# Thinning the hand-written semaphore waits around the layer norms, the z spill ring and the shared post-stage PSUM bank

A Trainium2 kernel in raw Bass, reviewed for correctness before it was run.

## The reference

~~~python
import numpy as np
import jax
import jax.numpy as jnp
def _softmax(x, axis=-1):
    return jax.nn.softmax(x, axis=axis)
def _gelu(x):
    return jax.nn.gelu(x, approximate=True)
def _silu(x):
    return jax.nn.silu(x)
def _sigmoid(x):
    return jax.nn.sigmoid(x)
def _layernorm(x, axis=-1, eps=1e-05):
    m = jnp.mean(x, axis=axis, keepdims=True)
    v = jnp.var(x, axis=axis, keepdims=True)
    return (x - m) / jnp.sqrt(v + eps)
def _scatter_add(tgt, idx, src, axis=0):
    return tgt.at[idx].add(src)
def _segment_sum(src, seg, n):
    return jax.ops.segment_sum(src, seg, n)
kernel_name = 'mk_adj_preln_d2_adj_r2_bd4ff5'
def setup_inputs(seed: int=0):
    np.random.seed(seed)
    _w = jnp.asarray
    def _rec_inputs():
        import jax
        import jax.numpy as jnp
        _gk = jax.random.key(seed)
        x = -0.000125 + 0.9999 * jax.random.normal(jax.random.fold_in(_gk, 1), (16, 512, 128), jnp.float32)
        _a = jax.random.bernoulli(jax.random.fold_in(_gk, 2), 0.015625, (512, 512))
        _a = jnp.logical_or(_a, jnp.swapaxes(_a, -1, -2))
        _a = jnp.logical_or(_a, jnp.eye(512, dtype=bool))
        _af = _a.astype(jnp.float32)
        _af = _af * jax.random.uniform(jax.random.fold_in(_gk, 3), (512, 512), jnp.float32, 0.05, 0.000488281)
        adj = _af
        return (x, adj)
    x, adj = _rec_inputs()
    def _L0_gnn_setup():
        import jax, jax.numpy as jnp
        import numpy as np
        B, T, D, H = (64, 1024, 128, 128)
        MAX_SKIP = 4
        def _lstm_last(Wih, Whh, bih, bhh, xs):
            N, _, Hd = xs.shape
            bias = bih + bhh
            def step(carry, x_t):
                h, c = carry
                g = x_t @ Wih.T + h @ Whh.T + bias
                i, f, gg, o = jnp.split(g, 4, axis=-1)
                c = jax.nn.sigmoid(f) * c + jax.nn.sigmoid(i) * jnp.tanh(gg)
                h = jax.nn.sigmoid(o) * jnp.tanh(c)
                return ((h, c), None)
            init = (jnp.zeros((N, Hd), xs.dtype), jnp.zeros((N, Hd), xs.dtype))
            (h_last, _), _ = jax.lax.scan(step, init, jnp.swapaxes(xs, 0, 1))
            return h_last
        key = jax.random.key(seed)
        ks = jax.random.split(key, 8)
        s = 0.05
        x = jax.random.normal(ks[0], (B, T, D), jnp.float32)
        adj = jax.random.uniform(ks[1], (T, T), jnp.float32) / T
        Wg0 = jax.random.normal(ks[2], (D, H), jnp.float32) * s
        bg0 = jnp.zeros((H,), jnp.float32)
        Wg1 = jax.random.normal(ks[3], (H, H), jnp.float32) * s
        bg1 = jnp.zeros((H,), jnp.float32)
        Wih = jax.random.normal(ks[4], (MAX_SKIP, 4 * H, H), jnp.float32) * s
        Whh = jax.random.normal(ks[5], (MAX_SKIP, 4 * H, H), jnp.float32) * s
        bih = jax.random.normal(ks[6], (MAX_SKIP, 4 * H), jnp.float32) * s
        bhh = jax.random.normal(ks[7], (MAX_SKIP, 4 * H), jnp.float32) * s
        return dict(x=x, adj=adj, Wg0=Wg0, bg0=bg0, Wg1=Wg1, bg1=bg1, Wih=Wih, Whh=Whh, bih=bih, bhh=bhh)
    _L0_gnn_all = _L0_gnn_setup()
    _L0_gnn_in = {k: v for k, v in _L0_gnn_all.items() if k in ('Wg0', 'bg0', 'Wg1', 'bg1', 'Wih', 'Whh', 'bih', 'bhh')}
    del _L0_gnn_all
    def _L1_gnn_setup():
        import jax, jax.numpy as jnp
        import numpy as np
        EPS = 1e-05
        def _batchnorm(x, gamma, beta):
            mu = jnp.mean(x, axis=0)
            var = jnp.var(x, axis=0)
            return (x - mu) * jax.lax.rsqrt(var + EPS) * gamma + beta
        key = jax.random.key(seed)
        ks = jax.random.split(key, 4)
        b, n, d, h, o = (32, 1024, 128, 256, 128)
        features = jax.random.normal(ks[0], (b, n, d), dtype=jnp.float32)
        A = jax.random.uniform(ks[1], (n, n), dtype=jnp.float32)
        lim1 = float(np.sqrt(6.0 / (d + h)))
        W1 = jax.random.uniform(ks[2], (h, d), minval=-lim1, maxval=lim1, dtype=jnp.float32)
        b1 = jnp.zeros((h,), jnp.float32)
        lim2 = float(np.sqrt(6.0 / (h + o)))
        W2 = jax.random.uniform(ks[3], (o, h), minval=-lim2, maxval=lim2, dtype=jnp.float32)
        b2 = jnp.zeros((o,), jnp.float32)
        g1 = jnp.ones((h,), jnp.float32)
        be1 = jnp.zeros((h,), jnp.float32)
        g2 = jnp.ones((o,), jnp.float32)
        be2 = jnp.zeros((o,), jnp.float32)
        return {'features': features, 'A': A, 'W1': W1, 'b1': b1, 'g1': g1, 'be1': be1, 'W2': W2, 'b2': b2, 'g2': g2, 'be2': be2}
    _L1_gnn_all = _L1_gnn_setup()
    _L1_gnn_in = {k: v for k, v in _L1_gnn_all.items() if k in ('W1', 'b1', 'g1', 'be1', 'W2', 'b2', 'g2', 'be2')}
    del _L1_gnn_all
    return {'x': x, 'adj': adj, 'L0_gnn_Wg0': _L0_gnn_in['Wg0'], 'L0_gnn_bg0': _L0_gnn_in['bg0'], 'L0_gnn_Wg1': _L0_gnn_in['Wg1'], 'L0_gnn_bg1': _L0_gnn_in['bg1'], 'L0_gnn_Wih': _L0_gnn_in['Wih'], 'L0_gnn_Whh': _L0_gnn_in['Whh'], 'L0_gnn_bih': _L0_gnn_in['bih'], 'L0_gnn_bhh': _L0_gnn_in['bhh'], 'L1_gnn_W1': _L1_gnn_in['W1'], 'L1_gnn_b1': _L1_gnn_in['b1'], 'L1_gnn_g1': _L1_gnn_in['g1'], 'L1_gnn_be1': _L1_gnn_in['be1'], 'L1_gnn_W2': _L1_gnn_in['W2'], 'L1_gnn_b2': _L1_gnn_in['b2'], 'L1_gnn_g2': _L1_gnn_in['g2'], 'L1_gnn_be2': _L1_gnn_in['be2']}
def reference(x, adj, L0_gnn_Wg0, L0_gnn_bg0, L0_gnn_Wg1, L0_gnn_bg1, L0_gnn_Wih, L0_gnn_Whh, L0_gnn_bih, L0_gnn_bhh, L1_gnn_W1, L1_gnn_b1, L1_gnn_g1, L1_gnn_be1, L1_gnn_W2, L1_gnn_b2, L1_gnn_g2, L1_gnn_be2):
    import jax
    import jax.numpy as jnp
    def _L0_gnn_ref(x, adj, Wg0, bg0, Wg1, bg1, Wih, Whh, bih, bhh):
        import jax, jax.numpy as jnp
        import numpy as np
        B, T, D, H = (64, 1024, 128, 128)
        MAX_SKIP = 4
        def _lstm_last(Wih, Whh, bih, bhh, xs):
            N, _, Hd = xs.shape
            bias = bih + bhh
            def step(carry, x_t):
                h, c = carry
                g = x_t @ Wih.T + h @ Whh.T + bias
                i, f, gg, o = jnp.split(g, 4, axis=-1)
                c = jax.nn.sigmoid(f) * c + jax.nn.sigmoid(i) * jnp.tanh(gg)
                h = jax.nn.sigmoid(o) * jnp.tanh(c)
                return ((h, c), None)
            init = (jnp.zeros((N, Hd), xs.dtype), jnp.zeros((N, Hd), xs.dtype))
            (h_last, _), _ = jax.lax.scan(step, init, jnp.swapaxes(xs, 0, 1))
            return h_last
        h = jax.nn.relu(jnp.einsum('ts,bsh->bth', adj, x @ Wg0 + bg0))
        h = jax.nn.relu(jnp.einsum('ts,bsh->bth', adj, h @ Wg1 + bg1))
        Bv, Tv, Hd = h.shape
        for p in range(1, MAX_SKIP + 1):
            nw = Tv // p
            wins = h[:, :nw * p, :].reshape(Bv * nw, p, Hd)
            last = _lstm_last(Wih[p - 1], Whh[p - 1], bih[p - 1], bhh[p - 1], wins)
            idx = jnp.arange(nw) * p + (p - 1)
            h = h.at[:, idx, :].set(last.reshape(Bv, nw, Hd))
        return h
    def _L1_gnn_ref(features, A, W1, b1, g1, be1, W2, b2, g2, be2):
        import jax, jax.numpy as jnp
        import numpy as np
        EPS = 1e-05
        def _batchnorm(x, gamma, beta):
            mu = jnp.mean(x, axis=0)
            var = jnp.var(x, axis=0)
            return (x - mu) * jax.lax.rsqrt(var + EPS) * gamma + beta
        b, n, d = features.shape
        A_norm = A + jnp.eye(n, dtype=A.dtype)
        deg = jnp.sum(A_norm, axis=0) + jnp.sum(A_norm, axis=1) - jnp.diagonal(A_norm)
        dinv = jax.lax.rsqrt(deg)
        A_hat = A_norm * dinv[:, None] * dinv[None, :]
        agg = jnp.einsum('nm,bmd->bnd', A_hat, features)
        x = agg.reshape(-1, d)
        h = jax.nn.relu(_batchnorm(x @ W1.T + b1, g1, be1))
        out = h @ W2.T + b2
        out = _batchnorm(out, g2, be2)
        return out.reshape(b, n, -1)
    h = jnp.maximum(_layernorm(x, axis=-1), 0.0)
    x = x + _L0_gnn_ref(h, adj, L0_gnn_Wg0, L0_gnn_bg0, L0_gnn_Wg1, L0_gnn_bg1, L0_gnn_Wih, L0_gnn_Whh, L0_gnn_bih, L0_gnn_bhh)
    h = jnp.maximum(_layernorm(x, axis=-1), 0.0)
    x = x + _L1_gnn_ref(h, adj, L1_gnn_W1, L1_gnn_b1, L1_gnn_g1, L1_gnn_be1, L1_gnn_W2, L1_gnn_b2, L1_gnn_g2, L1_gnn_be2)
    return x
_drawn_inputs = setup_inputs
def setup_inputs(seed=0):
    import zlib
    import numpy as np
    out = dict(_drawn_inputs(seed))
    spreads = {'L0_gnn_bg0': (0.0, 0.8),
     'L0_gnn_bg1': (0.0, 0.8),
     'L1_gnn_b1': (0.0, 0.8),
     'L1_gnn_g1': (1.0, 0.2),
     'L1_gnn_be1': (0.0, 0.1),
     'L1_gnn_b2': (0.0, 0.8),
     'L1_gnn_g2': (1.0, 0.2),
     'L1_gnn_be2': (0.0, 0.1)}
    factors = {'L0_gnn_Wg0': 8.0, 'L0_gnn_Wg1': 8.0, 'L0_gnn_Wih': 6.272, 'L0_gnn_Whh': 8.0}
    for name, (base, spread) in spreads.items():
        noise = np.random.default_rng([zlib.crc32(name.encode()), seed]).standard_normal(out[name].shape)
        drawn = base * np.exp(spread * noise) if base else spread * noise
        out[name] = jnp.asarray(drawn.astype(out[name].dtype))
    for name, factor in factors.items():
        out[name] = (out[name] * factor).astype(out[name].dtype)
    return out
~~~

## The kernel before

This version passed the check below.

Parts that the change does not touch are left out, as marked.

~~~python
import concourse.bass as bass
from concourse import mybir
from contextlib import ExitStack
F32 = mybir.dt.float32
F32R = mybir.dt.float32r
ALU = mybir.AluOpType
ACT = mybir.ActivationFunctionType
AX = mybir.AxisListType
EPS = 1e-5
P = 128
CHUNKS = 4
T = CHUNKS * P
BATCHES = 16
PER_ROUND = 4
ROUNDS = BATCHES // PER_ROUND
HALVES = 2
MAX_SKIP = 4
CHAINS = 2
I_GATE, F_GATE, G_GATE, O_GATE = range(4)
STEPS = [(1, 0, 0, 1), (1, 0, 1, 1)] + [(p, s, 0, 2) for p in range(2, MAX_SKIP + 1) for s in range(p)]
TURNS = [(chain, *step) for step in STEPS for chain in range(CHAINS)]
N_TURNS = len(TURNS)
def gates_of(step):
    return (I_GATE, G_GATE, O_GATE) if step == 0 else (F_GATE, I_GATE, G_GATE, O_GATE)
GATES_BEFORE = [0]
for _t in TURNS:
    GATES_BEFORE.append(GATES_BEFORE[-1] + len(gates_of(_t[2])))
N_GATES = GATES_BEFORE[-1]
LATER_BEFORE = [0]
for _t in TURNS:
    LATER_BEFORE.append(LATER_BEFORE[-1] + (_t[2] > 0))
N_LATER = LATER_BEFORE[-1]
GATE_BANKS = 6
assert N_GATES % GATE_BANKS == 0
END_ORDER = list(range(BATCHES - PER_ROUND, BATCHES)) + list(range(BATCHES - PER_ROUND))
AGG0, LIN0, LIN1, AGG1 = range(4)
N_PRE = 4 * PER_ROUND
T_ORDER = [CHAINS * 0, 2, 1, 3]
T_AT = {b: j for j, b in enumerate(T_ORDER)}
PRE_AFTER = [[] for _ in range(N_TURNS)]
POST_AFTER = [[] for _ in range(N_TURNS)]
# ... lines 42 to 56 left out
def at(r, per_round, more):
    return r * per_round + more
def later(r, more):
    return not isinstance(r, int) or r > 0 or more > 0
def g_count(r, b):
    return 8 * (b // 2) + 7 + b % 2 if isinstance(r, int) and r == 0 else at(r, N_PRE, 4 * b + 4)
def build(nc, x, adj, Wg0, bg0, Wg1, bg1, Wih, Whh, bih, bhh, W1, b1, g1, be1, W2, b2, g2, be2, out):
    x_rows = x.rearrange("b (p c) d -> b p (c d)", c=CHUNKS)
    out_rows = out.rearrange("b (p c) d -> b p (c d)", c=CHUNKS)
    z_dram = nc.dram_tensor("z_spill", (BATCHES, P, HALVES * T), F32).ap()
    x1_dram = nc.dram_tensor("x1_spill", (BATCHES, P, T), F32).ap()
    whole = ExitStack()
    main = ExitStack()
    with whole:
        def sb(name, shape, dt=F32, ctx=whole):
            return ctx.enter_context(nc.sbuf_tensor(name, shape, dt))
        def pair(name, shape, ctx=whole):
            return [sb(f"{name}_{part}", shape, F32R, ctx) for part in ("hi", "lo")]
        def sem(name):
            return whole.enter_context(nc.semaphore(name))
# ... lines 77 to 135 left out
        gate_ps = [whole.enter_context(nc.psum_tensor(f"gate_ps{i}", [P, T], F32)) for i in range(GATE_BANKS)]
        pre_ps = whole.enter_context(nc.psum_tensor("pre_ps", [P, T], F32))
        post_ps = whole.enter_context(nc.psum_tensor("post_ps", [P, T], F32))
# ... lines 139 to 174 left out
        BANKS = ([("adj", c) for c in range(CHUNKS)] + [("vec", 0), ("rowsum", 0)]
                 + [("wih", p) for p in range(MAX_SKIP)] + [("whh", p) for p in range(MAX_SKIP - 1)] + [("wlin", 0)])
        BANK_AT = {kind_i: k for k, kind_i in enumerate(BANKS)}
        PROLOGUE = [("bank", k) for k in range(4)] + [("bank", 4), ("bank", 5)]
# ... lines 179 to 188 left out
        def z_end(b):
            return z_back[:, b, :] if b < BATCHES - PER_ROUND else z_ring[:, b - (BATCHES - PER_ROUND), :]
        def pre_parts(k, b, ps, i):
            if k == AGG0:
# ... lines 193 to 200 left out
        def _(pool):
            nc.gpsimd.memset(ident[:, :], 0.0).then_inc(consts_ready, 1)
            pool.wait_ge(consts_ready, 1)
            nc.gpsimd.affine_select(out=ident[:, :], in_=ident[:, :], compare_op=ALU.not_equal, fill=1.0,
                                    base=0, pattern=[[-1, P]], channel_multiplier=1).then_inc(consts_ready, 1)
            nc.gpsimd.memset(f32(ones_r[:, :]), 1.0)
            for tile, value in ((minus_half, -0.5), (minus_one, -1.0), (eps, EPS)):
                nc.gpsimd.memset(tile[:, :], value)
            nc.gpsimd.memset(f32(bg0_row[:, :]), 0.0)
            nc.gpsimd.memset(f32(bg1_row[:, :]), 0.0)
            nc.gpsimd.memset(f32(rowsum_row[:, :]), 0.0)
            nc.gpsimd.memset(ones_f[:, :], 1.0).then_inc(consts_ready, 1)
            def layer_norm(n, y, src, mv, ln, stats, ready, after):
                pool.wait_ge(stats, n + 1)
                for sem_, value in after:
                    pool.wait_ge(sem_, value)
                nc.gpsimd.tensor_tensor(ln[:, 0, :], mv[:, :, 1], eps[:, :], ALU.add)
                nc.gpsimd.tensor_tensor(ln[:, 2, :], mv[:, :, 0], minus_one[:, :], ALU.mult)
                nc.gpsimd.drain()
                nc.gpsimd.tensor_tensor(ln[:, 1, :], ln[:, 0, :], minus_half[:, :], ALU.pow)
                nc.gpsimd.drain()
                for c in range(CHUNKS):
                    last = nc.gpsimd.tensor_scalar(y[:, c * P:(c + 1) * P], src[:, c * P:(c + 1) * P],
                                                   ln[:, 2, c:c + 1], ln[:, 1, c:c + 1], ALU.add, ALU.mult)
                last.then_inc(ready, 1)
            def norm_pre(n, b):
                layer_norm(n, x_pre[:, b % 2, :], x_pre[:, b % 2, :], mv_pre, ln_pre,
                           pre_stats, pre_y, [])
            def norm_post(n, b):
                layer_norm(n, y_post, x1[:, b, :], mv_post, ln_post, post_stats, post_y,
                           [(post_nlo, n)] if not isinstance(n, int) or n > 0 else [])
            for kind, b in PROLOGUE:
                if kind == "norm":
                    norm_pre(b, b)
            def round_(r, pre, post):
                for n in range(N_TURNS):
                    if pre:
                        for kind, b in PRE_AFTER[n]:
                            if kind == "stats":
                                norm_pre(at(r, PER_ROUND, PER_ROUND + b), b)
                    if post:
                        for kind, b in POST_AFTER[n]:
                            if kind == "stats":
                                norm_post(at(r, PER_ROUND, b - PER_ROUND), b)
                    if isinstance(r, int) and r == 0 and n == 2:
                        pool.wait_ge(deg_ready, 1)
                        nc.gpsimd.tensor_tensor(dinv[:, :], deg[:, :], minus_half[:, :], ALU.pow)\
                            .then_inc(dinv_ready, 1)
            round_(0, True, False)
            with pool.Fori(1, ROUNDS - 1) as r:
                round_(r, True, True)
            round_(ROUNDS - 1, False, True)
            for b in range(PER_ROUND):
                norm_post((ROUNDS - 1) * PER_ROUND + b, b)
            def batch_norm(bn, var, rstd):
                nc.gpsimd.tensor_tensor(bn[:, 3, :], bn[:, 2, :], minus_half[:, 0:bn.shape[2]], ALU.pow)\
                    .then_inc(rstd, 1)
            pool.wait_ge(bn1_var, 1)
            batch_norm(bn1, bn1_var, bn1_rstd)
            pool.wait_ge(bn1_ready, 1)
            for k, b in enumerate(END_ORDER):
                if b < BATCHES - PER_ROUND:
                    pool.wait_ge(z_in[b], 16)
                zz = z_end(b)[:, T:2 * T]
                nc.gpsimd.tensor_scalar(zz, zz, bn1[:, 4, 1:2], bn1[:, 5, 1:2], ALU.mult, ALU.add)\
                    .then_inc(t_pool, 1)
            pool.wait_ge(bn2_var, 1)
            batch_norm(bn2, bn2_var, bn2_rstd)
            pool.wait_ge(bn2_ready, 1)
            for k, b in enumerate(END_ORDER):
                if k % 3 == 2:
                    zz = z_end(b)
                    nc.gpsimd.tensor_scalar(zz[:, T:2 * T], zz[:, 0:T], bn2[:, 4, 0:1], bn2[:, 5, 0:1],
                                            ALU.mult, ALU.add).then_inc(y_pool, 1)
        @block.sync
        def _(sp):
            sp.dma_start(adj_raw[:, :, :], adj.rearrange("(c p) s -> p c s", p=P)).then_inc(adj_in, 16)
            sp.dma_start(x_pre[:, 0, :], x_rows[0]).then_inc(xpre_in[0], 16)
            sp.dma_start(x_pre[:, 1, :], x_rows[1]).then_inc(xpre_in[1], 16)
            for p in range(MAX_SKIP):
                sp.dma_start(wih_raw[:, 4 * p:4 * p + 4, :], Wih[p].rearrange("(g h) d -> h g d", g=4))\
                    .then_inc(wih_in[p], 16)
            for p in range(1, MAX_SKIP):
                sp.dma_start(whh_raw[:, 4 * p:4 * p + 4, :], Whh[p].rearrange("(g h) d -> h g d", g=4))\
                    .then_inc(whh_in[p - 1], 16)
            def load_x_pre(n, b):
                sp.wait_ge(pre_nlo, n - 1)
                sp.dma_start(x_pre[:, b % 2, :], x_rows[n]).then_inc(xpre_in[b % 2], 16)
            load_x_pre(2, 2)
            load_x_pre(3, 3)
            sp.wait_ge(deg_mm, 1)
            sp.wait_ge(fix_ready, 1)
            def round_(r, pre, post):
                if pre:
                    load_x_pre(at(r, PER_ROUND, 4), 0)
                    load_x_pre(at(r, PER_ROUND, 5), 1)
                if post:
                    for j, b in enumerate(T_ORDER):
                        sp.wait_ge(x1_ready, at(r, PER_ROUND, j + 1 - PER_ROUND))
                        sp.dma_start(x1_dram[at(r, PER_ROUND, b - PER_ROUND)], x1[:, b, :]).then_inc(x1_out[b], 16)
                for b in range(PER_ROUND):
                    if pre and b < 2:
                        load_x_pre(at(r, PER_ROUND, 6 + b), 2 + b)
                    if post:
                        sp.wait_ge(x1_out[b], at(r, 16, 0))
                        sp.wait_ge(post_y, at(r, PER_ROUND, b + 1 - PER_ROUND))
                    sp.dma_start(x1[:, b, :], x_rows[at(r, PER_ROUND, b)]).then_inc(x1_in[b], 16)
                    if post:
                        sp.wait_ge(z_ready, at(r, 2 * PER_ROUND, 2 * b + 2 - 2 * PER_ROUND))
                        sp.dma_start(z_dram[at(r, PER_ROUND, b - PER_ROUND)], z_ring[:, b, :]).then_inc(z_out[b], 16)
            round_(0, True, False)
            with sp.Fori(1, ROUNDS - 1) as r:
                round_(r, True, True)
            round_(ROUNDS - 1, False, True)
            for b in T_ORDER:
                sp.wait_ge(x1_ready, (ROUNDS - 1) * PER_ROUND + T_AT[b] + 1)
                sp.dma_start(x1_dram[(ROUNDS - 1) * PER_ROUND + b], x1[:, b, :]).then_inc(x1_out[b], 16)
            sp.wait_ge(h_lo_done, ROUNDS * N_TURNS)
            for b in range(PER_ROUND):
                sp.wait_ge(z_out[b], 16 * (ROUNDS - 1))
            for b in range(BATCHES - PER_ROUND):
                sp.dma_start(z_back[:, b, :], z_dram[b]).then_inc(z_in[b], 16)
            for b in range(PER_ROUND):
                sp.wait_ge(x1_out[b], 16 * ROUNDS)
            sp.dma_start(x1_back[:, :, :], x1_dram.rearrange("b p n -> p b n")).then_inc(x1b_in, 16)
            for k, b in enumerate(END_ORDER):
                sp.wait_ge(fin_ready, k + 1)
                sp.dma_start(out_rows[b], x1_back[:, b, :]).then_inc(stored, 16)
            sp.wait_ge(stored, 16 * BATCHES)
        @block.scalar
        def _(act):
            act.dma_start(wg_raw[:, 0, :], Wg0).then_inc(wlin_in, 16)
            act.dma_start(wg_raw[:, 1, :], Wg1).then_inc(wlin_in, 16)
            act.dma_start(w1_raw, W1.rearrange("(a h) d -> h a d", a=HALVES)).then_inc(wlin_in, 16)
            act.dma_start(w2_raw, W2.rearrange("o (a h) -> o a h", a=HALVES)).then_inc(wlin_in, 16)
            act.dma_start(vec_rows[0:16, :], bih.rearrange("p (g h) -> (p g) h", g=4)).then_inc(small_in, 16)
            act.dma_start(bhh_rows[:, :], bhh.rearrange("p (g h) -> (p g) h", g=4)).then_inc(small_in, 16)
            for row, v in ((V_B1, b1), (V_G1, g1), (V_BE1, be1)):
                act.dma_start(vec_rows[row:row + 2, :], v.rearrange("(a h) -> a h", a=HALVES)).then_inc(small_in, 16)
            for row, v in ((V_B2, b2), (V_G2, g2), (V_BE2, be2), (V_BE2 + 1, be2)):
                act.dma_start(vec_rows[row:row + 1, :], v.rearrange("(a h) -> a h", a=1)).then_inc(small_in, 16)
            for i, v in enumerate((bg0, bg1)):
                act.dma_start(bias_rows[:, i, :], v.partition_broadcast(P)).then_inc(small_in, 16)
            act.wait_ge(wlin_in, 64)
            nc.scalar.activation(wg0[0][:, :], wg_raw[:, 0, :], ACT.Copy)
            nc.scalar.activation(wg1[0][:, :], wg_raw[:, 1, :], ACT.Copy).then_inc(wg_hi, 1)
            act.wait_ge(small_in, 11 * 16)
            act.wait_ge(consts_ready, 3)
            for row in (0, 32, 64):
                nc.scalar.activation(bg0_row[row:row + 1, :], bias_rows[row:row + 1, 0, :], ACT.Copy)
# ... lines 351 to 355 left out
            def bank_hi(k):
                kind, i = BANKS[k]
                act.wait_ge(setup_mm, k + 1)
                ps = gate_ps[k % GATE_BANKS]
                if kind == "adj":
# ... lines 361 to 366 left out
                elif kind == "wih":
# ... lines 368 to 371 left out
                    else:
                        nc.scalar.activation(wih[0][:, 0, I_GATE, :], ps[:, 0:P], ACT.Copy)
                        last = nc.scalar.activation(wih[0][:, 0, G_GATE:, :].rearrange("p g h -> p (g h)"),
                                                    ps[:, G_GATE * P:4 * P], ACT.Copy)
                elif kind == "whh":
                    last = nc.scalar.activation(whh[0][:, i, :, :].rearrange("p g h -> p (g h)"), ps[:, :], ACT.Copy)
                else:
                    nc.scalar.activation(w1[0][:, :, :].rearrange("p a h -> p (a h)"), ps[:, 0:2 * P], ACT.Copy)
                    last = nc.scalar.activation(w2[0][:, :, :].rearrange("p a h -> p (a h)"), ps[:, 2 * P:], ACT.Copy)
                last.then_inc(setup_hi, 1)
            def normed(n, y, dst, ready, done):
                act.wait_ge(ready, n + 1)
                nc.scalar.activation(dst[0][:, :, :].rearrange("p c d -> p (c d)"), y, ACT.Relu).then_inc(done, 1)
            def pre_unit(k, q, b, ps, i):
                act.wait_ge(pre_mm, q + 1)
                dst, src, func = pre_parts(k, b, ps, i)
                nc.scalar.activation(dst[0], src, func).then_inc(pre_hi, 1)
            for kind, i in PROLOGUE:
                if kind == "bank":
                    bank_hi(i)
                elif kind == "norm":
                    normed(i, x_pre[:, i % 2, :], nrm[i % 2], pre_y, pre_nhi)
                else:
                    pre_unit(kind, pre_number(i, kind), i, (pre_ps, post_ps)[i % 2], i % 2)
            def hid_out(rho, b, half, ps, spilled):
                act.wait_ge(hid_mm, at(rho, 2 * PER_ROUND, 2 * b + half + 1))
                if spilled:
                    act.wait_ge(z_out[b], at(rho, 16, 0))
                nc.scalar.activation(z_ring[:, b, half * T:(half + 1) * T], ps[:, :], ACT.Identity,
                                     bias=vec[:, V_B1 + half:V_B1 + half + 1]).then_inc(z_ready, 1)
            def agg_out(rho, b, ps, i):
                act.wait_ge(agg_mm, at(rho, PER_ROUND, b + 1))
                nc.scalar.activation(agg[i][0][:, :], ps[:, :], ACT.Copy).then_inc(agg_hi, 1)
            def round_(r, pre, post):
                first_post = isinstance(r, int) and r == 1
                for n, (chain, p, step, sub, nb) in enumerate(TURNS):
                    size = nb * (T // p)
                    if later(r, n - CHAINS + 1):
                        if not (isinstance(r, int) and r == 0 and n < CHAINS):
                            act.wait_ge(h_lo_done, at(r, N_TURNS, n - CHAINS + 1))
                    for j, g in enumerate(gates_of(step)):
                        k = GATES_BEFORE[n] + j
                        act.wait_ge(gates_mm, at(r, N_GATES, k + 1))
                        nc.scalar.activation(gate[:, chain, g, 0:size], gate_ps[k % GATE_BANKS][:, 0:size],
                                             ACT.Tanh if g == G_GATE else ACT.Sigmoid,
                                             bias=gate_bias[:, 4 * (p - 1) + g:4 * (p - 1) + g + 1])\
                            .then_inc(gates_act, 1)
                    act.wait_ge(cell_ready, at(r, N_TURNS, n + 1))
                    nc.scalar.activation(gate[:, chain, G_GATE, 0:size], cell[:, chain, 0:size], ACT.Tanh)\
                        .then_inc(tanh_ready, 1)
                    if pre:
                        for kind, b in PRE_AFTER[n]:
                            if kind == "norm":
                                normed(at(r, PER_ROUND, PER_ROUND + b), x_pre[:, b % 2, :], nrm[0], pre_y, pre_nhi)
                            elif kind != "stats":
                                pre_unit(kind, at(r, N_PRE, N_PRE + 4 * b + kind), b, pre_ps, 0)
# ... lines 428 to 448 left out
            for k, b in enumerate(END_ORDER):
                def z2_out(k):
                    act.wait_ge(out_mm, k + 1)
                    nc.scalar.activation(z_end(END_ORDER[k])[:, 0:T], gate_ps[k % GATE_BANKS][:, :], ACT.Identity,
                                         bias=vec[:, V_B2:V_B2 + 1]).then_inc(z2_ready, 1)
                act.wait_ge(t_dve, k + 1)
                act.wait_ge(t_pool, k + 1)
                if k >= 2:
                    act.wait_ge(out_mm, k - 1)
                nc.scalar.activation(hid[k % 2][0][:, :, :].rearrange("p a t -> p (a t)"), z_end(b), ACT.Relu)\
                    .then_inc(hid_hi, 1)
                if k >= 1:
                    z2_out(k - 1)
            z2_out(BATCHES - 1)
            act.wait_ge(bn2_ready, 1)
            for k, b in enumerate(END_ORDER):
                if k % 3 != 2:
# ... lines 466 to 469 left out
        def _(dve):
            def low(dst, src, hi, relu=False):
                if relu:
                    return nc.vector.scalar_tensor_tensor(out=dst, in0=src, scalar=0.0, in1=f32(hi),
# ... lines 474 to 484 left out
            def bank_lo(k):
# ... lines 486 to 488 left out
                if kind == "adj":
                    last = low(adj_t[1][:, i, :], ps[:, :], adj_t[0][:, i, :])
                elif kind == "vec":
                    last = nc.vector.tensor_tensor(gate_bias[:, :], ps[:, 32:48], vec[:, 0:16], ALU.add)
                elif kind == "rowsum":
                    last = low(rowsum_row[32:33, :], ps[32:33, :], rowsum_row[32:33, :])
                elif kind == "wih" and i == 0:
                    low(wih[1][:, 0, I_GATE, :], ps[:, 0:P], wih[0][:, 0, I_GATE, :])
                    last = low(wih[1][:, 0, G_GATE:, :].rearrange("p g h -> p (g h)"), ps[:, G_GATE * P:4 * P],
                               wih[0][:, 0, G_GATE:, :].rearrange("p g h -> p (g h)"))
                elif kind in ("wih", "whh"):
                    w = wih if kind == "wih" else whh
                    hi, lo = (part[:, i, :, :].rearrange("p g h -> p (g h)") for part in w)
                    last = low(lo, ps[:, :], hi)
                else:
                    for n, w in enumerate((w1, w2)):
                        hi, lo = (part[:, :, :].rearrange("p a h -> p (a h)") for part in w)
                        last = low(lo, ps[:, 2 * n * P:2 * (n + 1) * P], hi)
                last.then_inc(setup_lo, 1)
            def stats(src, bn, mv, ready):
                for c in range(CHUNKS):
                    nc.vector.bn_stats(bn[:, c, :], src[:, c * P:(c + 1) * P])
                nc.vector.drain()
                for c in range(CHUNKS):
                    last = nc.vector.bn_aggr(mv[:, c, :], bn[:, c, :])
                last.then_inc(ready, 1)
            def stats_pre(n, rho, b):
                dve.wait_ge(xpre_in[b % 2], at(rho, 32, 16 * (b // 2 + 1)))
                if not isinstance(n, int) or n > 0:
                    dve.wait_ge(pre_y, n)
                stats(x_pre[:, b % 2, :], bn_pre, mv_pre, pre_stats)
            def stats_post(n, rho, b):
                dve.wait_ge(x1_ready, at(rho, PER_ROUND, T_AT[b] + 1))
                if not isinstance(n, int) or n > 0:
                    dve.wait_ge(post_y, n)
                stats(x1[:, b, :], bn_post, mv_post, post_stats)
            def normed(n, y, dst, hi_done, done):
                dve.wait_ge(hi_done, n + 1)
                hi, lo = (part[:, :, :].rearrange("p c d -> p (c d)") for part in dst)
                low(lo, y, hi, relu=True).then_inc(done, 1)
            def pre_unit(k, q, b, ps, i):
                dve.wait_ge(pre_hi, q + 1)
                dst, src, func = pre_parts(k, b, ps, i)
                low(dst[1], src, dst[0], relu=func == ACT.Relu).then_inc(pre_lo, 1)
            for kind, i in PROLOGUE:
                if kind == "bank":
                    bank_lo(i)
                    if i == 3:
                        dve.wait_ge(adj_in, 16)
                        dve.wait_ge(consts_ready, 3)
                        for c in range(CHUNKS):
                            last = nc.vector.tensor_tensor(deg_fix[:, c, :], adj_raw[:, c, c * P:(c + 1) * P],
                                                           ident[:, :], ALU.mult)
                        last.then_inc(fix_part, 1)
                        dve.wait_ge(fix_part, 1)
                        for c in range(CHUNKS):
                            last = nc.vector.tensor_tensor(deg_fix[:, c, :], ident[:, :], deg_fix[:, c, :],
                                                           ALU.subtract)
                        last.then_inc(fix_ready, 1)
                elif kind == "norm":
                    stats_pre(i, 0, i)
                    normed(i, x_pre[:, i % 2, :], nrm[i % 2], pre_nhi, pre_nlo)
                else:
                    pre_unit(kind, pre_number(i, kind), i, (pre_ps, post_ps)[i % 2], i % 2)
            def turned(rho, b, ps):
                dve.wait_ge(turn_mm, at(rho, PER_ROUND, T_AT[b] + 1))
                dve.wait_ge(x1_in[b], at(rho, 16, 16))
                nc.vector.tensor_tensor(x1[:, b, :], ps[:, :], x1[:, b, :], ALU.add).then_inc(x1_ready, 1)
            def agg_out(rho, b, ps, i):
                dve.wait_ge(agg_hi, at(rho, PER_ROUND, b + 1))
                low(agg[i][1][:, :], ps[:, :], agg[i][0][:, :]).then_inc(agg_lo, 1)
            def hid_stats(rho, b, half):
                dve.wait_ge(z_ready, at(rho, 2 * PER_ROUND, 2 * b + half + 1))
                nc.vector.bn_stats(stats1[:, half, at(rho, PER_ROUND, b), :],
                                   z_ring[:, b, half * T:(half + 1) * T]).then_inc(z_stats, 1)
# ... lines 564 to 598 left out
            def round_(r, pre, post):
                for n, (chain, p, step, sub, nb) in enumerate(TURNS):
# ... lines 601 to 607 left out
                    if step > 0:
                        m = LATER_BEFORE[n]
                        dve.wait_ge(gates_act, at(r, N_GATES, k + 1))
                        nc.vector.tensor_tensor(c_, f_, c_, ALU.mult).then_inc(fc_done, 1)
                        dve.wait_ge(gates_act, at(r, N_GATES, k + 3))
                        nc.vector.tensor_tensor(i_, i_, g_, ALU.mult).then_inc(ig_done, 1)
                        dve.wait_ge(fc_done, at(r, N_LATER, m + 1))
                        dve.wait_ge(ig_done, at(r, N_LATER, m + 1))
                        nc.vector.tensor_tensor(c_, c_, i_, ALU.add).then_inc(cell_ready, 1)
                    else:
                        dve.wait_ge(gates_act, at(r, N_GATES, k + 2))
                        nc.vector.tensor_tensor(c_, i_, g_, ALU.mult).then_inc(cell_ready, 1)
                    dve.wait_ge(tanh_ready, at(r, N_TURNS, n + 1))
                    if step == p - 1:
                        def tokens(part):
                            return part[:, b0:b0 + nb, step:windows * p:p]
                        h, hi, lo = tokens(h32), tokens(hs[0]), tokens(hs[1])
                        if p == 1 and later(r, -1):
                            dve.wait_ge(turn_mm, at(r, PER_ROUND, n + 1 - PER_ROUND))
                        o3, t3 = (v.rearrange("p (b w) -> p b w", b=nb) for v in (o_, g_))
                    else:
                        h, hi, lo, o3, t3 = i_, hstep[0][:, chain, 0:size], hstep[1][:, chain, 0:size], o_, g_
                    nc.vector.tensor_tensor(h, o3, t3, ALU.mult).then_inc(h_done, 1)
                    dve.wait_ge(h_done, at(r, N_TURNS, n + 1))
                    nc.vector.tensor_copy(hi, h).then_inc(h_hi_done, 1)
                    dve.wait_ge(h_hi_done, at(r, N_TURNS, n + 1))
                    low(lo, h, hi).then_inc(h_lo_done, 1)
                    if isinstance(r, int) and r == 0:
                        hat_steps(n)
                    if pre:
                        for kind, b in PRE_AFTER[n]:
                            if kind == "stats":
                                stats_pre(at(r, PER_ROUND, PER_ROUND + b), r + 1, b)
                            elif kind == "norm":
                                normed(at(r, PER_ROUND, PER_ROUND + b), x_pre[:, b % 2, :], nrm[0], pre_nhi, pre_nlo)
                            else:
                                pre_unit(kind, at(r, N_PRE, N_PRE + 4 * b + kind), b, pre_ps, 0)
                    if post:
                        rho = r - 1
                        for kind, b in POST_AFTER[n]:
                            if kind == "turn":
                                turned(rho, b, post_ps)
                            elif kind == "stats":
                                stats_post(at(rho, PER_ROUND, b), rho, b)
                            elif kind == "norm":
                                normed(at(rho, PER_ROUND, b), y_post[:, :], nrm[1], post_nhi, post_nlo)
                            elif kind == "agg":
                                agg_out(rho, b, post_ps, 1)
                            else:
                                hid_stats(rho, b, int(kind[-1]))
            round_(0, True, False)
            with dve.Fori(1, ROUNDS - 1) as r:
                round_(r, True, True)
            round_(ROUNDS - 1, False, True)
            rho = ROUNDS - 1
            for b in T_ORDER:
                turned(rho, b, (pre_ps, post_ps)[T_AT[b] % 2])
            stats_post(rho * PER_ROUND, rho, 0)
            normed(rho * PER_ROUND, y_post[:, :], nrm[0], post_nhi, post_nlo)
            for b in range(PER_ROUND):
                if b + 1 < PER_ROUND:
                    stats_post(rho * PER_ROUND + b + 1, rho, b + 1)
                agg_out(rho, b, gate_ps[b % 2], b % 2)
                if b + 1 < PER_ROUND:
                    normed(rho * PER_ROUND + b + 1, y_post[:, :], nrm[(b + 1) % 2], post_nhi, post_nlo)
                for half in range(HALVES):
                    hid_stats(rho, b, half)
            def batch_norm(groups, bn, gamma, beta, mv, var, rstd, scale, part, ready):
                for a, group in enumerate(groups):
                    last = nc.vector.bn_aggr(bn[:, 0:2, a], group)
                last.then_inc(mv, 1)
                dve.wait_ge(mv, 1)
                nc.vector.tensor_scalar(bn[:, 2, :], bn[:, 1, :], EPS, None, ALU.add).then_inc(var, 1)
                dve.wait_ge(rstd, 1)
# ... lines 682 to 684 left out
                dve.wait_ge(part, 1)
                nc.vector.tensor_tensor(bn[:, 5, :], beta, bn[:, 5, :], ALU.subtract).then_inc(ready, 1)
            dve.wait_ge(z_stats, 2 * BATCHES)
            batch_norm([stats1[:, a, :, :].rearrange("p b s -> p (b s)") for a in range(HALVES)], bn1,
# ... lines 689 to 720 left out
        def _(pe):
# ... lines 722 to 725 left out
            def bank(k):
# ... lines 727 to 746 left out
                elif kind in ("wih", "whh"):
                    pe.wait_ge((wih_in if kind == "wih" else whh_in)[i], 16)
                    for g in range(4):
                        if kind == "wih" and i == 0 and g == F_GATE:
# ... lines 751 to 793 left out
            def agg_mms(n, ps, i):
                pe.wait_ge(post_nlo, n + 1)
                for c in range(CHUNKS):
                    last = product(ps[:, :], [part[:, c, :] for part in nrm[i]], [part[:, c, :] for part in hat],
# ... lines 798 to 820 left out
            def round_(r, pre, post):
                for n, (chain, p, step, sub, nb) in enumerate(TURNS):
# ... lines 823 to 832 left out
                    for j, g in enumerate(gates_of(step)):
                        k = GATES_BEFORE[n] + j
                        if later(r, k - GATE_BANKS + 1):
                            pe.wait_ge(gates_act, at(r, N_GATES, k - GATE_BANKS + 1))
                        ps = gate_ps[k % GATE_BANKS][:, 0:size].rearrange("p (b w) -> p b w", b=nb)
                        last = product(ps, [part[:, p - 1, g, :] for part in wih], inputs, True, step == 0)
# ... lines 839 to 842 left out
                        last.then_inc(gates_mm, 1)
                    if isinstance(r, int) and r == 0:
                        deg_steps(n)
                    if pre:
                        for kind, b in PRE_AFTER[n]:
                            if kind not in ("stats", "norm"):
                                pre_unit(kind, b, at(r, N_PRE, N_PRE + 4 * b + kind),
                                         at(r, PER_ROUND, PER_ROUND + b + 1), pre_ps, 0)
                    if post:
                        rho = r - 1
                        for kind, b in POST_AFTER[n]:
                            if kind == "turn":
                                j = T_AT[b]
                                if j > 0:
                                    pe.wait_ge(x1_ready, at(rho, PER_ROUND, j))
                                elif later(rho, 0):
                                    pe.wait_ge(z_ready, at(rho, 2 * PER_ROUND, 0))
                                pe.wait_ge(h_lo_done, at(r, N_TURNS, 0))
                                turn(b, post_ps)
                            elif kind == "agg":
                                if b == 0:
                                    pe.wait_ge(x1_ready, at(rho, PER_ROUND, PER_ROUND))
                                else:
                                    pe.wait_ge(z_ready, at(rho, 2 * PER_ROUND, 2 * b))
                                if b == 0:
                                    pe.wait_ge(hat_part, 5 * CHUNKS)
                                agg_mms(at(rho, PER_ROUND, b), post_ps, 1)
                            elif kind == "hid0":
                                pe.wait_ge(agg_lo, at(rho, PER_ROUND, b + 1))
                                hid_mms(0, post_ps, 1)
                            elif kind == "hid1":
                                pe.wait_ge(z_ready, at(rho, 2 * PER_ROUND, 2 * b + 1))
                                hid_mms(1, post_ps, 1)
            round_(0, True, False)
            with pe.Fori(1, ROUNDS - 1) as r:
                round_(r, True, True)
            round_(ROUNDS - 1, False, True)
            rho = ROUNDS - 1
            pe.wait_ge(h_lo_done, ROUNDS * N_TURNS)
            pe.wait_ge(z_ready, 2 * PER_ROUND * rho)
            for b in T_ORDER:
                if T_AT[b] >= 2:
                    pe.wait_ge(x1_ready, rho * PER_ROUND + T_AT[b] - 1)
                turn(b, (pre_ps, post_ps)[T_AT[b] % 2])
            pe.wait_ge(gates_act, ROUNDS * N_GATES)
            agg_mms(rho * PER_ROUND, gate_ps[0], 0)
            for b in range(PER_ROUND):
# ... lines 890 to 894 left out
                for half in range(HALVES):
                    if 2 * b + half >= 4:
                        pe.wait_ge(z_ready, 2 * PER_ROUND * rho + 2 * b + half - 3)
                    hid_mms(half, gate_ps[2 + (2 * b + half) % 4], b % 2)
            pe.wait_ge(z_ready, 2 * BATCHES)
            for k in range(BATCHES):
                pe.wait_ge(hid_lo, k + 1)
# ... lines 902 to 919 left out
_INS = ['x', 'adj'] + ['L0_gnn_' + n for n in ('Wg0', 'bg0', 'Wg1', 'bg1', 'Wih', 'Whh', 'bih', 'bhh')] \
    + ['L1_gnn_' + n for n in ('W1', 'b1', 'g1', 'be1', 'W2', 'b2', 'g2', 'be2')]
def kernel(**inputs):
# ... lines 923 to 927 left out
    for name in _INS:
        a = np.ascontiguousarray(inputs[name])
        arrays[f"in_{name}"] = a
        args.append(nc.dram_tensor(f"in_{name}", a.shape, mybir.dt.from_np(a.dtype), kind="ExternalInput").ap())
    out = nc.dram_tensor("out", inputs["x"].shape, F32, kind="ExternalOutput").ap()
# ... lines 933 to 936 left out
~~~

## The change

The change removes waits that other waits already imply: the statistics no longer wait for the previous normalisation, and the Pool layer norm no longer waits for the previous low part. Each `z_out` semaphore gets a credit of 16 at the start, so that `hid_out` waits for a positive count in every round, the first included. Before the first turn of a round, PE waits on the round's first gate activation instead of on a `z_ready` count from the round before. Arithmetic, layout and schedule stay as they were.

~~~diff
--- before.py
+++ after.py
@@ -209,12 +209,10 @@
             nc.gpsimd.memset(f32(bg0_row[:, :]), 0.0)
             nc.gpsimd.memset(f32(bg1_row[:, :]), 0.0)
             nc.gpsimd.memset(f32(rowsum_row[:, :]), 0.0)
             nc.gpsimd.memset(ones_f[:, :], 1.0).then_inc(consts_ready, 1)
-            def layer_norm(n, y, src, mv, ln, stats, ready, after):
+            def layer_norm(n, y, src, mv, ln, stats, ready):
                 pool.wait_ge(stats, n + 1)
-                for sem_, value in after:
-                    pool.wait_ge(sem_, value)
                 nc.gpsimd.tensor_tensor(ln[:, 0, :], mv[:, :, 1], eps[:, :], ALU.add)
                 nc.gpsimd.tensor_tensor(ln[:, 2, :], mv[:, :, 0], minus_one[:, :], ALU.mult)
                 nc.gpsimd.drain()
                 nc.gpsimd.tensor_tensor(ln[:, 1, :], ln[:, 0, :], minus_half[:, :], ALU.pow)
@@ -224,12 +222,11 @@
                                                    ln[:, 2, c:c + 1], ln[:, 1, c:c + 1], ALU.add, ALU.mult)
                 last.then_inc(ready, 1)
             def norm_pre(n, b):
                 layer_norm(n, x_pre[:, b % 2, :], x_pre[:, b % 2, :], mv_pre, ln_pre,
-                           pre_stats, pre_y, [])
+                           pre_stats, pre_y)
             def norm_post(n, b):
-                layer_norm(n, y_post, x1[:, b, :], mv_post, ln_post, post_stats, post_y,
-                           [(post_nlo, n)] if not isinstance(n, int) or n > 0 else [])
+                layer_norm(n, y_post, x1[:, b, :], mv_post, ln_post, post_stats, post_y)
             for kind, b in PROLOGUE:
                 if kind == "norm":
                     norm_pre(b, b)
             def round_(r, pre, post):
@@ -273,8 +270,10 @@
                     nc.gpsimd.tensor_scalar(zz[:, T:2 * T], zz[:, 0:T], bn2[:, 4, 0:1], bn2[:, 5, 0:1],
                                             ALU.mult, ALU.add).then_inc(y_pool, 1)
         @block.sync
         def _(sp):
+            for b in range(PER_ROUND):
+                sp.sem_inc(z_out[b], 16)
             sp.dma_start(adj_raw[:, :, :], adj.rearrange("(c p) s -> p c s", p=P)).then_inc(adj_in, 16)
             sp.dma_start(x_pre[:, 0, :], x_rows[0]).then_inc(xpre_in[0], 16)
             sp.dma_start(x_pre[:, 1, :], x_rows[1]).then_inc(xpre_in[1], 16)
             for p in range(MAX_SKIP):
@@ -316,9 +315,9 @@
                 sp.wait_ge(x1_ready, (ROUNDS - 1) * PER_ROUND + T_AT[b] + 1)
                 sp.dma_start(x1_dram[(ROUNDS - 1) * PER_ROUND + b], x1[:, b, :]).then_inc(x1_out[b], 16)
             sp.wait_ge(h_lo_done, ROUNDS * N_TURNS)
             for b in range(PER_ROUND):
-                sp.wait_ge(z_out[b], 16 * (ROUNDS - 1))
+                sp.wait_ge(z_out[b], 16 * ROUNDS)
             for b in range(BATCHES - PER_ROUND):
                 sp.dma_start(z_back[:, b, :], z_dram[b]).then_inc(z_in[b], 16)
             for b in range(PER_ROUND):
                 sp.wait_ge(x1_out[b], 16 * ROUNDS)
@@ -395,9 +394,9 @@
                     pre_unit(kind, pre_number(i, kind), i, (pre_ps, post_ps)[i % 2], i % 2)
             def hid_out(rho, b, half, ps, spilled):
                 act.wait_ge(hid_mm, at(rho, 2 * PER_ROUND, 2 * b + half + 1))
                 if spilled:
-                    act.wait_ge(z_out[b], at(rho, 16, 0))
+                    act.wait_ge(z_out[b], at(rho, 16, 16))
                 nc.scalar.activation(z_ring[:, b, half * T:(half + 1) * T], ps[:, :], ACT.Identity,
                                      bias=vec[:, V_B1 + half:V_B1 + half + 1]).then_inc(z_ready, 1)
             def agg_out(rho, b, ps, i):
                 act.wait_ge(agg_mm, at(rho, PER_ROUND, b + 1))
@@ -511,17 +510,13 @@
                 nc.vector.drain()
                 for c in range(CHUNKS):
                     last = nc.vector.bn_aggr(mv[:, c, :], bn[:, c, :])
                 last.then_inc(ready, 1)
-            def stats_pre(n, rho, b):
+            def stats_pre(rho, b):
                 dve.wait_ge(xpre_in[b % 2], at(rho, 32, 16 * (b // 2 + 1)))
-                if not isinstance(n, int) or n > 0:
-                    dve.wait_ge(pre_y, n)
                 stats(x_pre[:, b % 2, :], bn_pre, mv_pre, pre_stats)
-            def stats_post(n, rho, b):
+            def stats_post(rho, b):
                 dve.wait_ge(x1_ready, at(rho, PER_ROUND, T_AT[b] + 1))
-                if not isinstance(n, int) or n > 0:
-                    dve.wait_ge(post_y, n)
                 stats(x1[:, b, :], bn_post, mv_post, post_stats)
             def normed(n, y, dst, hi_done, done):
                 dve.wait_ge(hi_done, n + 1)
                 hi, lo = (part[:, :, :].rearrange("p c d -> p (c d)") for part in dst)
@@ -545,9 +540,9 @@
                             last = nc.vector.tensor_tensor(deg_fix[:, c, :], ident[:, :], deg_fix[:, c, :],
                                                            ALU.subtract)
                         last.then_inc(fix_ready, 1)
                 elif kind == "norm":
-                    stats_pre(i, 0, i)
+                    stats_pre(0, i)
                     normed(i, x_pre[:, i % 2, :], nrm[i % 2], pre_nhi, pre_nlo)
                 else:
                     pre_unit(kind, pre_number(i, kind), i, (pre_ps, post_ps)[i % 2], i % 2)
             def turned(rho, b, ps):
@@ -636,9 +631,9 @@
                         hat_steps(n)
                     if pre:
                         for kind, b in PRE_AFTER[n]:
                             if kind == "stats":
-                                stats_pre(at(r, PER_ROUND, PER_ROUND + b), r + 1, b)
+                                stats_pre(r + 1, b)
                             elif kind == "norm":
                                 normed(at(r, PER_ROUND, PER_ROUND + b), x_pre[:, b % 2, :], nrm[0], pre_nhi, pre_nlo)
                             else:
                                 pre_unit(kind, at(r, N_PRE, N_PRE + 4 * b + kind), b, pre_ps, 0)
@@ -647,9 +642,9 @@
                         for kind, b in POST_AFTER[n]:
                             if kind == "turn":
                                 turned(rho, b, post_ps)
                             elif kind == "stats":
-                                stats_post(at(rho, PER_ROUND, b), rho, b)
+                                stats_post(rho, b)
                             elif kind == "norm":
                                 normed(at(rho, PER_ROUND, b), y_post[:, :], nrm[1], post_nhi, post_nlo)
                             elif kind == "agg":
                                 agg_out(rho, b, post_ps, 1)
@@ -661,13 +656,13 @@
             round_(ROUNDS - 1, False, True)
             rho = ROUNDS - 1
             for b in T_ORDER:
                 turned(rho, b, (pre_ps, post_ps)[T_AT[b] % 2])
-            stats_post(rho * PER_ROUND, rho, 0)
+            stats_post(rho, 0)
             normed(rho * PER_ROUND, y_post[:, :], nrm[0], post_nhi, post_nlo)
             for b in range(PER_ROUND):
                 if b + 1 < PER_ROUND:
-                    stats_post(rho * PER_ROUND + b + 1, rho, b + 1)
+                    stats_post(rho, b + 1)
                 agg_out(rho, b, gate_ps[b % 2], b % 2)
                 if b + 1 < PER_ROUND:
                     normed(rho * PER_ROUND + b + 1, y_post[:, :], nrm[(b + 1) % 2], post_nhi, post_nlo)
                 for half in range(HALVES):
@@ -854,10 +849,10 @@
                             if kind == "turn":
                                 j = T_AT[b]
                                 if j > 0:
                                     pe.wait_ge(x1_ready, at(rho, PER_ROUND, j))
-                                elif later(rho, 0):
-                                    pe.wait_ge(z_ready, at(rho, 2 * PER_ROUND, 0))
+                                else:
+                                    pe.wait_ge(gates_act, at(r, N_GATES, 1))
                                 pe.wait_ge(h_lo_done, at(r, N_TURNS, 0))
                                 turn(b, post_ps)
                             elif kind == "agg":
                                 if b == 0:
~~~

## The check

The check is the build for the chip, then a run in the instruction-level simulator with its race detector on. The run must end, and the outputs must be finite and agree with the reference within bounds. The ways it can end:

A. it passes
B. a data race: two accesses to the same memory (SBUF, PSUM or DRAM) that nothing orders, a PSUM bank conflict among them
C. a semaphore race: a wait that different increments can meet, or an increment or clear that is not ordered with a wait and can change what the wait sees
D. deadlock or hang: instructions wait on each other for ever, whether the build finds the cycle, the simulator stops, or the run times out
E. NaN or inf turns up in an output or on the way
F. wrong values: finite, but they differ from the reference by more than the check allows
G. a read of memory that was never written or still holds another tile's data, or an access out of bounds
H. the build refuses the kernel: no space, an operand or instruction that the hardware rules do not allow, or a check of the builder such as low-precision accumulation
I. the chip stops the program with an error

## The review, before the run

The main risk is whether each removed wait was really redundant.

**`mv_pre`, `bn_pre`, `ln_pre`.** DVE writes `mv_pre` and Pool reads it in `layer_norm`. `dve.wait_ge(pre_y, n)` used to protect sample n-1's read.
- What remains is DVE `normed(n-1)`, with `dve.wait_ge(hi_done, n + 1)` on `pre_nhi`. ACT raises that only after `act.wait_ge(ready, n + 1)` on `pre_y`.
- If `normed(n-1)` precedes `stats_pre(n)` in the DVE stream, the old fact is known even earlier.
- `bn_aggr(n-1)` against `bn_stats(n)` on `bn_pre`, and Pool's reuse of `ln_pre`, close through the same chain.
- The prologue shows this order: `stats_pre(0, i)` then `normed(i, ...)`.

**`y_post`, `mv_post`, `ln_post`.** Pool overwrites the single `y_post` after ACT and DVE have read it.
- Pool now relies on `pool.wait_ge(stats, n + 1)`. That increment is on the last `bn_aggr`, behind `nc.vector.drain()`, so DVE's earlier `low` from `y_post` has completed.
- That `low` had itself waited for ACT through `post_nhi`.
- The tail has the right order: `stats_post(rho, 0)`, `normed`, then `stats_post(rho, b + 1)` ahead of the next `normed`.

**In-loop order, the least trusted place.** The lines that fill `PRE_AFTER` and `POST_AFTER` are not shown. A `stats` of b+1 ahead of the `norm` of b would make these removals a race. Single `nrm[0]`/`nrm[1]` targets and one `y_post` make stats, norm, units per batch the natural order. Four batches of about five slots fit 22 turns without crossing.

**`z_out`.** `sp.sem_inc(z_out[b], 16)` gives 16. Spills run in rounds 1, 2 and 3, so the total is 16 + 48 = 64.
- `hid_out` waits for 16·rho + 16: 16, 32, 48, and 64 in the tail. Each equals the credit plus all earlier spills of that slot.
- SP's final wait of `16 * ROUNDS` is 64, which is all three spills. Both visible waits moved by 16.
- The first spill follows `z_ready`, which follows ACT's wait for 16. No DMA increment can therefore meet the wait meant for the credit, and one spill per semaphore is in flight at a time.
- The Trainium skill's DMA page advises a dedicated semaphore that is zero at first DMA use. This departs from that advice, but the counts are unambiguous and remain multiples of 16.

**`post_ps` at the first turn.** The last reader in the previous round is ACT's `hid_out`, formerly covered by `z_ready` at 8·rho.
- PE now waits for `gates_act` at 78r + 1, the first gate activation of round r. ACT issues it after every `hid_out` of round r-1.
- A later ACT completion covers earlier ones. The passing version already relies on this: in `bank_hi` only `last` carries `setup_hi`.
- At r = 1 the old wait was for zero, so the new one is stricter. `h_lo_done` at 22r still covers `h32` and the DVE readers of the prologue.

**Deadlock.** N_GATES is 2·(5·3 + 6·4) = 78. PE issues the gate matmuls of turn n before its post items, so gate 0 of round r is already queued. ACT needs only that matmul, its older work and `h_lo_done` at 22r - 1. None of these depends on the turn PE is about to issue.

**Calls.** All visible calls of `layer_norm`, `stats_pre` and `stats_post` match the shorter signatures. `rho` in the tail is defined.

**Memory and numerics.** No address, shape, dtype or operation changes. The `x1` and `x_pre` reloads keep `post_y`, `x1_out` and `pre_nlo`.

**Remaining doubt.** The hidden schedule, and whether the builder and detector accept an engine increment on a semaphore that DMAs also raise.

Chances: A 80, B 7, C 4, D 2, E 1, F 1, G 1, H 3, I 1.

Forecast: A

## The result

The version passed the check.

## Which parts matter

Each of these was run through the same check:

- the change without its part at lines 213 to 231 (from `def layer_norm(n, y, src, mv, ln, stats, ready, after):`) of the kernel before: passed the check
- the change without its part at lines 277 to 320 (from `sp.dma_start(adj_raw[:, :, :], adj.rearrange("(c p) s -> p c s", p=P))`) of the kernel before: deadlocked ("DeadlockException: Deadlock detected! / simulate(): machine quiescent with 14 timeline(s) still parked — deadlock: /   core 0 I-1149: parked on SemWait { wait: SyncWait { sync_type: semaphore, id: 155, ant_name: Some("z_out0"), wait_mode: sem_ge_reg, wait_value: None, wait_reg: Some("Activation_tmp_1146") }, receive_overhead_ns: 8 }")

## Why

The result rests on three replacements, each of which keeps the old order by another route.

**The `z_out` credit.** In `hid_out`, ACT first waits with `act.wait_ge(z_out[b], at(rho, 16, 16))`, and only then issues the activation that raises `z_ready`. On SP, the wait `sp.wait_ge(z_ready, at(r, 2 * PER_ROUND, 2 * b + 2 - 2 * PER_ROUND))` stands before the `dma_start` that raises `z_out[b]`.

At r = 1, slot 0, ACT wants 16 on `z_out[0]` and SP wants 2 on `z_ready`. Without the credit neither count can rise: the first spill would supply ACT's 16, but it comes after the `z_ready` that ACT has yet to raise.

The run without the part at lines 277 to 320 shows this. The simulator stopped with ACT parked on `z_out0` in mode `sem_ge_reg`. The tool printed no trip; the first loop trip follows from the counts. `sp.sem_inc(z_out[b], 16)` opens that wait.

Afterwards the wait 16·rho + 16 equals the credit plus every earlier spill of the slot, so the credit never stands in for a spill. Three spills add 48, and `16 * ROUNDS` is 64, so `z_back` loads only after the last spill.

Two slips would go wrong the other way (not run). With the credit and the old `at(rho, 16, 0)`, the wait at rho = 1 would be met by the credit alone and would no longer cover the spill. With the credit and the old `16 * (ROUNDS - 1)`, two spills would satisfy SP, and `z_dram` could be read before the third had landed.

**The layer-norm buffers.** Pool no longer waits for `post_nlo`. It still has `pool.wait_ge(stats, n + 1)`, which is raised by DVE's last `bn_aggr`. In the printed tail, DVE issues `normed` of one batch, then `stats_post` of the next. With `nc.vector.drain()` ahead of `bn_aggr`, the earlier `low` out of `y_post` is therefore done, and it had waited for ACT through `hi_done`.

The removed `pre_y` and `post_y` waits in the statistics follow the same way: `normed` waits on ACT's high part, and ACT waits on Pool's `ready`.

Restoring the Pool wait also passed. Together with the pass of the whole version, this shows that the wait changes no verdict. Statistics issued ahead of the previous `normed` would break the chain (not run).

**`post_ps` at the first turn.** PE now waits for `gates_act` at `at(r, N_GATES, 1)`, which is 78r + 1. ACT issues that gate activation at the start of round r, behind its post work of round r-1, so the last reads of `post_ps` by ACT are covered. `h_lo_done` at 22r covers the DVE work issued up to the last `low` of round r-1. DVE's reads of `post_ps` in that round's post work are also behind `x1_ready` and `agg_lo`, for which PE waits before `agg` and `hid0`.

The wait cannot block itself: PE issues the gate matmuls of a turn before the post items of that turn. Placing it ahead of the first gate matmul would hang PE (not run).

**What is not settled.** The tables that fix the loop order are among the lines left out, so the in-loop order rests on the passing run. The statistics waits and the `post_ps` wait were not tried separately.

## On a chip

The Trainium skill's DMA page asks that a DMA semaphore be 0 at its first DMA use, while each `z_out[b]` stands at 16 when its first spill is issued; the simulator accepted this, and nothing shown tries it on a chip. The orders that rest on a later instruction of one engine covering its earlier ones, such as `gates_act` for the `post_ps` reads, come from the code and this simulator pass.

## The review in hindsight

The forecast was right. The deciding step was the count on `z_out`: credit 16, three spills, waits of 16, 32, 48 and 64, and a final wait of 64. The remark that "The first spill follows `z_ready`, which follows ACT's wait for 16" already contains the cycle that the run without the credit fell into. It was used there only to rule out a semaphore race; the review did not add that the credit is what keeps the loop from deadlocking.

The `post_ps` argument was also worked with numbers, 78r + 1 and 22r - 1, and the placement of the gate matmuls before the post items closed the deadlock question. The review named the in-loop order as the least trusted place, which is fair, since the printed lines show that order only in the prologue and the tail.

## What to carry to other kernels

When a wait in a ring is raised so that the first trip also waits for a positive count, find the credit that opens it. Without one here, the writer waited for a spill that waited for the writer, and the run deadlocked. When a credit is added (on a semaphore that DMAs raise, see On a chip first), recount every wait on that semaphore, the final one included, so that the credit never replaces a real completion. When a wait is dropped as implied, name the chain that remains and check that it follows program order on the engine that raises the remaining count. Check too that the raising instruction completes after the accesses it stands for, as the `nc.vector.drain()` ahead of `bn_aggr` provides here.
